# A change to a kernel

A Trainium2 kernel in Tile. Each change is traced through the code before it is run; then its result is given, and at the end why.

## The inputs

From the reference program:

~~~python
kernel_name = 'mk_seq_preln_d4_jaxref_r8_30f0a4'
~~~

The reference program's inputs, by name, type and shape:

~~~text
L0_attn_x: float32 [16, 256, 128]
L0_attn_gamma: float32 [128]
L0_attn_w_q: float32 [128, 1024]
L0_attn_w_kv: float32 [128, 2048]
L0_attn_null_kv: float32 [16, 4, 64]
L0_attn_q_scale: float32 [64]
L0_attn_k_scale: float32 [64]
L0_attn_w_out: float32 [1024, 128]
L0_ffn_w1: float32 [128, 512]
L0_ffn_b1: float32 [512]
L0_ffn_w2: float32 [512, 128]
L0_ffn_b2: float32 [128]
L1_attn_Wc_down: float32 [128, 64]
L1_attn_Wq_up: float32 [64, 128]
L1_attn_Wkv_up: float32 [64, 16]
L1_attn_Wc_proj: float32 [128, 128]
L1_ffn_w1_w: float32 [512, 128]
L1_ffn_w1_s: float32 [512]
L1_ffn_w2_w: float32 [512, 128]
L1_ffn_w2_s: float32 [512]
L1_ffn_h1_w: float32 [512, 512]
L1_ffn_h1_s: float32 [512]
L1_ffn_h2_w: float32 [512, 512]
L1_ffn_h2_s: float32 [512]
L1_ffn_w3_w: float32 [128, 512]
L1_ffn_w3_s: float32 [128]
L2_attn_W_qkv: float32 [128, 3072]
L2_attn_b_qkv: float32 [3072]
L2_attn_W_out: float32 [1024, 128]
L2_attn_b_out: float32 [128]
L2_ffn_gate_w: float32 [8, 128]
L2_ffn_gate_b: float32 [8]
L2_ffn_w1: float32 [8, 512, 128]
L2_ffn_b1: float32 [8, 512]
L2_ffn_w2: float32 [8, 128, 512]
L2_ffn_b2: float32 [8, 128]
L3_attn_w_in: float32 [384, 128]
L3_attn_b_in: float32 [384]
L3_attn_w_out: float32 [128, 128]
L3_attn_b_out: float32 [128]
L3_ffn_W_r: float32 [128, 128]
L3_ffn_W_k: float32 [128, 128]
L3_ffn_W_v: float32 [128, 128]
L3_ffn_mu_r: float32 [128]
L3_ffn_mu_k: float32 [128]
~~~

## The kernel

This version passes the check below. Parts that the changes do not touch are left out, as marked.

~~~python
import math
from contextlib import ExitStack
import concourse.bass as bass
import concourse.tile as tile
from concourse import mybir
from concourse.masks import make_identity
from concourse._compat import with_exitstack
F32 = mybir.dt.float32
U32 = mybir.dt.uint32
AF = mybir.ActivationFunctionType
ALU = mybir.AluOpType
AX = mybir.AxisListType
P = 128
B, T, D = 16, 256, 128
NH = 16
# ... lines 16 to 33 left out
def _offsets(spec):
    at, o = {}, 0
    for name, n in spec:
        at[name] = (o, o + n)
# ... lines 38 to 40 left out
def preln_d4_kernel(ctx: ExitStack, tc: tile.TileContext, x_in, vecs, rows, bv2, nullk, nullv,
                    wa0, wlat, wb1, wa2, wb2, gatew, moeb2, wa3, out):
    nc = tc.nc
    PSUM = bass.MemoryType.PSUM
    cp = ctx.enter_context(tc.tile_pool(name="const", bufs=1))
    xp = ctx.enter_context(tc.tile_pool(name="x", bufs=1))
    wp = ctx.enter_context(tc.tile_pool(name="weights", bufs=1))
    lnp = ctx.enter_context(tc.tile_pool(name="ln", bufs=2))
    pss = ctx.enter_context(tc.tile_pool(name="ps_s", bufs=4, space=PSUM))
    pst = ctx.enter_context(tc.tile_pool(name="ps_t", bufs=3, space=PSUM))
    pso = ctx.enter_context(tc.tile_pool(name="ps_o", bufs=1, space=PSUM))
    def bank(pool, tag):
        return pool.tile([P, 512], F32, tag=tag, name=tag)
# ... lines 54 to 62 left out
    def load(spec, src, tag, parts=P, by=1):
        at, n = _offsets(spec)
        t = wp.tile([parts, n], F32, tag=tag, name=f"w_{tag}")
        for a, z in at.values():
            step = max(1024, (z - a) // by)
# ... lines 68 to 94 left out
    ident = cp.tile([P, P], F32, tag="ident", name="ident")
# ... lines 96 to 107 left out
    def causal(tag, window):
        m = cp.tile([P, 384], F32, tag=tag, name=tag)
        nc.gpsimd.memset(m, 0.0)
        nc.gpsimd.affine_select(out=m[:, 0:128], in_=m[:, 0:128], compare_op=ALU.is_ge, fill=NEG,
                                base=0, pattern=[[-1, 128]], channel_multiplier=1)
        nc.gpsimd.affine_select(out=m[:, 128:384], in_=m[:, 128:384], compare_op=ALU.is_ge, fill=NEG,
                                base=128, pattern=[[-1, 256]], channel_multiplier=1)
        if window:
# ... lines 116 to 130 stand in the diff
            dve(n)
# ... lines 132 to 156 stand in the diff
            nc.tensor.transpose(ps[:, i * P:(i + 1) * P], xn[:, i, :], ident)
        return ps
    def mm(o, lhsT, rhs, start=True, stop=True, **kw):
        nc.tensor.matmul(o, lhsT, rhs, start=start, stop=stop, **kw)
    def x_of(b):
        return xg[b // 2][:, (b % 2) * 2:(b % 2) * 2 + 2, :]
    def tok_major_add(b, y):
        nc.vector.tensor_tensor(x_of(b), y[:, 0:256].rearrange("p (c d) -> p c d", d=D), x_of(b), ALU.add)
        dve(256)
    def to_xnT(pool, xn, nt, gamma=None):
        ps = transposed(xn, nt)
        xnT = pool.tile([P, nt * P], F32, tag="xnT", name="xnT")
        if gamma is not None:
            act(xnT, ps[:, 0:nt * P], AF.Copy, nt * P, scale=gamma)
# ... lines 171 to 245 stand in the diff
        o_ps = bank(pso, "o")
        for pair in range(2):
            for k, (kc, q0, at) in enumerate(blocks):
                for j in range(2):
                    hj = 2 * pair + j
                    h = 4 * u + hj
                    mm(o_ps[j * 64:j * 64 + 64, pair * 256 + q0:pair * 256 + 256], V[:, kc, h * 64:(h + 1) * 64],
                       pT[:, hj, at:at + 256 - q0], k == 0 and pair == 0, k == len(blocks) - 1,
                       skip_group_check=True)
        evac(OT[:, 2 * u:2 * u + 2, :], o_ps.rearrange("p (c q) -> p c q", c=2))
    def wide_out(b, tiles, w_out, more=None):
        y = bank(pst, "t")
        OT = tiles["OT"]
        for qc in range(2):
            for c in range(8):
                mm(y[:, qc * P:(qc + 1) * P], OT[:, c, qc * P:(qc + 1) * P], w_out[:, c * D:(c + 1) * D],
                   c == 0, c == 7 and more is None)
            if more is not None:
                more(y, qc)
        tok_major_add(b, y)
    def narrow_keys(pool, KT):
        KM = pool.tile([P, 4, 256], F32, tag="KM", name="KM")
# ... lines 268 to 275 stand in the diff
            r = slice(32 * g, 32 * g + 32)
            if u == 0:
# ... lines 278 to 308 stand in the diff
        qc = 0 if u == 0 else 1
        for k in range(4):
            hh, kc = (k, 0) if u == 0 else (2 * u - 2 + k // 2, k % 2)
            a = (256 if hh == 3 else 0) + qc * P
            for g in range(4):
                mm(o_ps[32 * g:32 * g + 32, a:a + P], st["V"](kc, g, hh), pT[:, k, g * P:(g + 1) * P],
                   u == 0 and k == 0, u == 2 and k == 3, skip_group_check=True)
        if u == 2:
            oT = pool.tile([P, 512], F32, tag="oT", name="oT")
            evac(oT, o_ps)
            st["oT"] = oT
    def narrow_out1(pool, b, st):
        t = bank(pst, "t")
        for i in range(4):
            nc.tensor.transpose(t[:, i * P:(i + 1) * P], st["oT"][:, i * P:(i + 1) * P], ident)
        t5 = t.rearrange("p (s q g r) -> p s q g r", s=2, q=2, g=4)
        rs = pool.tile([P, 2, 4, 4], F32, tag="rsum", name="rsum")
        o_sb = pool.tile([P, 2, 4, 4, 8], F32, tag="o_sb", name="o_sb")
        for q in range(2):
            nc.vector.reciprocal(rs[:, q, :, 0:3], t5[:, 0, q, :, 24:27])
            nc.vector.reciprocal(rs[:, q, :, 3:4], t5[:, 1, q, :, 24:25])
            nc.vector.tensor_tensor(o_sb[:, q, :, 0:3, :],
                                    t5[:, 0, q, :, 0:24].rearrange("p g (h d) -> p g h d", d=8),
                                    rs[:, q, :, 0:3].unsqueeze(3).broadcast_to([P, 4, 3, 8]), ALU.mult)
            nc.vector.tensor_tensor(o_sb[:, q, :, 3, :], t5[:, 1, q, :, 0:8],
                                    rs[:, q, :, 3:4].broadcast_to([P, 4, 8]), ALU.mult)
            dve(460)
        st["o_sb"] = o_sb
    def narrow_out2(pool, b, st):
        t = bank(pst, "t")
        for qc in range(2):
            nc.tensor.transpose(t[:, qc * P:(qc + 1) * P],
                                st["o_sb"][:, qc].rearrange("p g h d -> p (g h d)"), ident)
        st["yT"] = pool.tile([P, 256], F32, tag="yT", name="yT")
        evac(st["yT"], t[:, 0:256], 256)
    def narrow_out3(b, st, w_out):
        y = bank(pst, "t")
        for qc in range(2):
            mm(y[:, qc * P:(qc + 1) * P], st["yT"][:, qc * P:(qc + 1) * P], w_out)
        tok_major_add(b, y)
    with tc.tile_pool(name="a0c", bufs=1) as ac, tc.tile_pool(name="a0", bufs=2) as ap:
        wqkv = w0[:, w0_at["qkv"][0]:w0_at["qkv"][1]]
# ... lines 351 to 356 left out
        bias = ac.tile([P, NH, 258], F32, tag="bias", name="bias")
# ... lines 358 to 360 left out
        kqs = ac.tile([P, 1], F32, tag="kqs", name="kqs")
        nc.vector.scalar_tensor_tensor(kqs, vec("qs"), 8.0, vec("ks"), ALU.mult, ALU.mult)
        nsq = ac.tile([16, 2, 64], F32, tag="nsq", name="nsq")
        nc.vector.tensor_tensor(nsq, nk_raw, nk_raw, ALU.mult)
        nss = ac.tile([16, 2], F32, tag="nss", name="nss")
        nc.vector.tensor_reduce(nss, nsq, AX.X, ALU.add)
        nc.vector.tensor_scalar(nss, nss, 1e-24, None, ALU.max)
        rsqrt(nss, 2)
        nkn = ac.tile([16, 2, 64], F32, tag="nkn", name="nkn")
        nc.vector.tensor_tensor(nkn, nk_raw, nss.unsqueeze(2).broadcast_to([16, 2, 64]), ALU.mult)
        nk_ps = bank(pst, "t")
        nc.tensor.transpose(nk_ps[:, 0:16], nkn.rearrange("p j d -> p (j d)"), ident[0:16, 0:16])
        nkT = ac.tile([P, 8, 2], F32, tag="nkT", name="nkT")
        nc.vector.tensor_scalar(nkT.rearrange("p c n -> p (c n)"), nk_ps[:, 0:16], kqs, None, ALU.mult)
        nv_ps = bank(pst, "t")
        for c in range(8):
            mm(nv_ps[0:32, 0:D], nv_sb[:, c, :], wout[:, c * D:(c + 1) * D], c == 0, c == 7)
# ... lines 378 to 386 stand in the diff
            V = ap.tile([P, 2, 1024], F32, tag="V", name="V")
            pn = ap.tile([P, 2, 16, 2], F32, tag="pn", name="pn")
# ... lines 389 to 462 stand in the diff
                nc.tensor.transpose(t[0:32, qc * P:(qc + 1) * P],
                                    st["pn"][:, qc].rearrange("p h n -> p (h n)"), ident)
            st["pnT"] = ap.tile([32, 256], F32, tag="pnT", name="pnT")
            evac(st["pnT"], t[0:32, 0:256], 256)
# ... lines 467 to 473 stand in the diff
            x = xg[g]
            xnT = to_xnT(fp, layernorm(x, 4), 4)
            nc.gpsimd.tensor_tensor(x, x, row_over("f0b2", 4), ALU.add)
            hT = fp.tile([P, 4, 512], F32, tag="hT", name="hT")
            for c in range(4):
                ps = bank(pss, "s")
                mm(ps, w0[:, o1 + c * P:o1 + (c + 1) * P], xnT)
                nc.scalar.activation(hT[:, c, :], ps, AF.Gelu, bias=vec("f0b1", c))
            y = bank(pst, "t")
            for i in range(4):
                for c in range(4):
                    mm(y[:, i * P:(i + 1) * P], hT[:, c, i * P:(i + 1) * P],
                       w0[:, o2 + c * D:o2 + (c + 1) * D], c == 0, c == 3)
            nc.vector.tensor_tensor(x, y.rearrange("p (c d) -> p c d", d=D), x, ALU.add)
    with tc.tile_pool(name="a1c", bufs=1) as ac, tc.tile_pool(name="a1", bufs=2) as ap:
        mask1 = causal("mask1", False)
        wdown = w0[:, w0_at["down"][0]:w0_at["down"][1]]
        wproj = w0[:, w0_at["proj"][0]:w0_at["proj"][1]]
        lq, lk, lv = wl_at["q"], wl_at["k"], wl_at["v"]
        ones1 = ac.tile([P, 4, 32], F32, tag="ones1", name="ones1")
        nc.gpsimd.memset(ones1, 0.0)
# ... lines 495 to 503 stand in the diff
            mm(ps[0:64, 0:256], wdown, xnT)
            lat = ap.tile([64, 256], F32, tag="lat", name="lat")
            evac(lat, ps[0:64, 0:256], 256)
            yield
            QT = ap.tile([P, 256], F32, tag="QT", name="QT")
            KT = ap.tile([P, 256], F32, tag="KT", name="KT")
            ps = bank(pst, "t")
            mm(ps[:, 0:256], wl[:, lq[0]:lq[1]], lat)
            mm(ps[:, 256:512], wl[:, lk[0]:lk[1]], lat)
            act(QT, ps[:, 0:256], AF.Copy, 256, scale=1.0 / math.sqrt(8.0))
            evac(KT, ps[:, 256:512], 256)
            st.update(QT=QT, KM=narrow_keys(ap, KT))
            yield
            V = ap.tile([P, 2, 4, 32], F32, tag="V", name="V")
            ps = bank(pst, "t")
            for i in range(2):
                mm(ps[:, i * P:(i + 1) * P], lat[:, i * P:(i + 1) * P], wl[:, lv[0]:lv[1]])
            nc.vector.tensor_tensor(V, ps[:, 0:256].rearrange("p (c h d) -> p c h d", c=2, h=4),
                                    ones1.unsqueeze(1).broadcast_to([P, 2, 4, 32]), ALU.add)
# ... lines 523 to 538 stand in the diff
        for g in range(8):
            x = xg[g]
            xnT = to_xnT(fp, layernorm(x, 4), 4)
            hT = fp.tile([P, 4, 512], F32, tag="hT", name="hT")
            for c in range(4):
                pa = bank(pss, "s")
                mm(pa, w1[:, at["w1"] + c * P:at["w1"] + (c + 1) * P], xnT)
                pb = bank(pss, "s")
                mm(pb, w1[:, at["w2"] + c * P:at["w2"] + (c + 1) * P], xnT)
                sl = fp.tile([P, 512], F32, tag="silu", name="silu")
                nc.scalar.activation(sl, pa, AF.Silu, scale=vec("f1s1", c))
                nc.vector.scalar_tensor_tensor(hT[:, c, :], pb, vec("f1s2", c), sl, ALU.mult, ALU.mult)
            for name, s in (("h1", "f1h1"), ("h2", "f1h2")):
                nT = fp.tile([P, 4, 512], F32, tag=name, name=name)
                for o in range(4):
                    ps = bank(pss, "s")
                    for c in range(4):
                        a = at[name] + c * 512 + o * P
                        mm(ps, w1[:, a:a + P], hT[:, c, :], c == 0, c == 3)
                    nc.scalar.activation(nT[:, o, :], ps, AF.Gelu, scale=vec(s, o))
                hT = nT
            y = bank(pst, "t")
            for i in range(4):
                for c in range(4):
                    a = at["w3"] + c * D
                    mm(y[:, i * P:(i + 1) * P], hT[:, c, i * P:(i + 1) * P], w1[:, a:a + D],
                       c == 0, c == 3)
            ys = fp.tile([P, 4, D], F32, tag="ys", name="ys")
            nc.vector.tensor_tensor(ys, y.rearrange("p (c d) -> p c d", d=D), row_over("f1s3", 4), ALU.mult)
            nc.gpsimd.tensor_tensor(x, x, ys, ALU.add)
    w3, w3_at = load(WB2, wb2, "wB")
    with tc.tile_pool(name="a2c", bufs=1) as ac, tc.tile_pool(name="a2", bufs=2) as ap:
        bv = ac.tile([P, 1024], F32, tag="bv", name="bv")
        nc.scalar.dma_start(out=bv, in_=bv2.broadcast_to([P, 1024]))
# ... lines 573 to 582 stand in the diff
            V = ap.tile([P, 2, 1024], F32, tag="V", name="V")
            st.update(QT=QT, KT=KT, V=V)
            yield
            for c in range(8):
                ps = bank(pst, "t")
                mm(ps[:, 0:256], wqkv[:, c * P:(c + 1) * P], xnT)
                mm(ps[:, 256:512], wqkv[:, 1024 + c * P:1024 + (c + 1) * P], xnT)
                nc.vector.tensor_scalar(QT[:, c, :], ps[:, 0:256], vec("a2bq", c), 0.125, ALU.add, ALU.mult)
                dve(320)
                act(KT[:, c, :], ps[:, 256:512], AF.Identity, 256, bias=vec("a2bk", c))
                yield
            for i in range(2):
                for c in range(2):
                    ps = bank(pst, "t")
                    mm(ps, xnT[:, i * P:(i + 1) * P], wqkv[:, 2048 + c * 512:2048 + (c + 1) * 512])
                    nc.vector.tensor_tensor(V[:, i, c * 512:(c + 1) * 512], ps,
                                            bv[:, c * 512:(c + 1) * 512], ALU.add)
# ... lines 600 to 618 stand in the diff
        for g in range(8):
            x = xg[g]
            xnT = to_xnT(fp, layernorm(x, 4), 4)
            lg_ps = bank(pso, "o")
            for i in range(4):
                mm(lg_ps[:, i * 8:(i + 1) * 8], xnT[:, i * P:(i + 1) * P], gw_sb)
            lg = fp.tile([P, 4, 8], F32, tag="lg", name="lg")
            nc.vector.tensor_tensor(lg, lg_ps[:, 0:32].rearrange("p (c e) -> p c e", e=8),
                                    row_over("gb", 4), ALU.add)
# ... lines 628 to 645 left out
            for e in range(8):
# ... lines 647 to 657 left out
                for i in range(4):
                    for c in range(4):
                        a = e2 + (e * 4 + c) * D
                        mm(y[:, i * P:(i + 1) * P], hT[:, c, i * P:(i + 1) * P], w3[:, a:a + D],
                           c == 0, c == 3)
                for i in range(4):
                    nc.vector.scalar_tensor_tensor(x[:, i, :], y[:, i * P:(i + 1) * P], oh[:, i, e:e + 1],
                                                   x[:, i, :], ALU.mult, ALU.add)
    with tc.tile_pool(name="a3c", bufs=1) as ac, tc.tile_pool(name="a3", bufs=2) as ap:
        mask3 = causal("mask3", True)
        at = {k: a for k, (a, _) in w4_at.items()}
        VP = []
        for k in range(2):
            t = ac.tile([P, 2, 4, 4, 32], F32, tag=f"VP{k}", name=f"VP{k}")
            nc.gpsimd.memset(t, 0.0)
            for hh in range(4):
# ... lines 674 to 683 stand in the diff
            KT = ap.tile([P, 256], F32, tag="KT", name="KT")
            ps = bank(pst, "t")
            mm(ps[:, 0:256], w4[:, at["q"]:at["q"] + P], xnT)
            mm(ps[:, 256:512], w4[:, at["k"]:at["k"] + P], xnT)
            nc.vector.tensor_scalar(QT, ps[:, 0:256], vec("a3bq"), 1.0 / math.sqrt(8.0), ALU.add, ALU.mult)
            act(KT, ps[:, 256:512], AF.Identity, 256, bias=vec("a3bk"))
            dve(320)
            st.update(QT=QT, KM=narrow_keys(ap, KT))
            yield
            V = ap.tile([P, 2, D], F32, tag="V", name="V")
            ps = bank(pst, "t")
            for i in range(2):
                mm(ps[:, i * P:(i + 1) * P], xnT[:, i * P:(i + 1) * P], w4[:, at["v"]:at["v"] + D])
            nc.vector.tensor_tensor(V, ps[:, 0:256].rearrange("p (c d) -> p c d", d=D),
                                    row_over("a3bv", 2), ALU.add)
            dve(256)
            vp = VP[b % 2]
            V4 = V.rearrange("p c (g h d) -> p c g h d", g=4, h=4)
            for hh in range(4):
                a = 8 * (hh % 3)
# ... lines 704 to 719 stand in the diff
            ps = transposed(layernorm(x, 4), 4)
            xs = fp.tile([P, 2, 257], F32, tag="xs", name="xs")
            nc.gpsimd.memset(xs[:, :, 0:1], 0.0)
            evac(xs[:, :, 1:257], ps.rearrange("p (b t) -> p b t", b=2))
# ... lines 724 to 728 left out
            nc.vector.scalar_tensor_tensor(xk, df, vec("muk"), prev, ALU.mult, ALU.add)
            nc.vector.scalar_tensor_tensor(xr, df, vec("mur"), prev, ALU.mult, ALU.add)
            k_ps = bank(pss, "s")
            mm(k_ps, w4[:, at["fk"]:at["fk"] + D], xk.rearrange("p b t -> p (b t)"))
# ... lines 733 to 750 left out
def _pack(i):
# ... lines 752 to 754 left out
    def chunks(w):
# ... lines 756 to 801 left out
def kernel(**inputs):
# ... lines 803 to 809 left out
    for name, a in _pack({k: _np.asarray(v) for k, v in inputs.items()}).items():
        arrays[f"in_{name}_dram"] = a
        args.append(nc.dram_tensor(f"in_{name}_dram", a.shape, _mybir.dt.from_np(a.dtype), kind="ExternalInput").ap())
    args.append(nc.dram_tensor("out_0_dram", (B, T, D), F32, kind="ExternalOutput").ap())
# ... lines 814 to 817 left out
~~~

## The check

Each version is built for the chip and then run in the instruction-level simulator with its race detector on. The run must end, and the outputs must be finite and agree with the reference within bounds. A version can fail by a data race, a semaphore race, a deadlock, NaN or inf, wrong values, a read of memory that it has not written, or a refusal by the build. The simulator fills memory that was never written with NaN and refuses most reads of bytes that still belong to an earlier tile. Tile gives a tile its slot at its first write; tiles of one tag take their slots in the order in which the code first writes them, while other ready work may be reordered; a deadlock over slots is found when the kernel is built.

## Change 1, to the kernel above

~~~diff
--- before.py
+++ after.py
@@ -116,15 +116,14 @@
             nc.gpsimd.affine_select(out=m[:, 128:384], in_=m[:, 128:384], compare_op=ALU.is_ge,
                                     fill=NEG, base=0, pattern=[[1, 256]], channel_multiplier=-1)
         return m
-    PE_ORDER = {mybir.EngineType.PE}
     load_ns = {"act": 0.0, "dve": 0.0}
     def act(out_ap, in_ap, func, n, **kw):
-        load_ns["act"] += n / 1.2 + 150 + (93 if "accum_out" in kw else 0)
+        load_ns["act"] += n / 1.2 + 70 + (93 if "accum_out" in kw else 0)
         return nc.scalar.activation(out_ap, in_ap, func, **kw)
     def dve(n):
-        load_ns["dve"] += n / 0.96 + 70
+        load_ns["dve"] += n * 1.04 + 70
     def evac(out_ap, in_ap, n=512):
-        if load_ns["act"] + n / 1.2 <= load_ns["dve"] + n / 0.96:
+        if load_ns["act"] + n / 1.2 <= load_ns["dve"] + n * 1.04:
             load_ns["act"] += n / 1.2 + 60
             nc.scalar.copy(out_ap, in_ap)
         else:
@@ -132,25 +131,30 @@
             nc.vector.tensor_copy(out_ap, in_ap)
     def rsqrt(t, n):
         nc.gpsimd.tensor_tensor(t, t, mhalf[:t.shape[0]].broadcast_to([t.shape[0], n]), ALU.pow)
-    def layernorm(src, nt, times=1):
+    def ln_stats(src, nt, times=1):
         st = lnp.tile([P, 4, 6], F32, tag="ln_st", name="ln_st", bufs=3)
         mv = lnp.tile([P, 4, 2], F32, tag="ln_mv", name="ln_mv", bufs=3)
         rs = lnp.tile([P, 4], F32, tag="ln_rs", name="ln_rs", bufs=3)
-        xn = lnp.tile([P, 4, D], F32, tag="ln_xn", name="ln_xn")
         for i in range(nt):
             nc.vector.bn_stats(st[:, i, :], src[:, i, :])
             nc.vector.bn_aggr(mv[:, i, :], st[:, i, :])
-            dve(280)
+            dve(200)
         if times == 1:
             nc.gpsimd.tensor_scalar(rs[:, 0:nt], mv[:, 0:nt, 1], LN_EPS, 1.0, ALU.add, ALU.mult)
         else:
             nc.gpsimd.tensor_scalar(rs[:, 0:nt], mv[:, 0:nt, 1], 1.0 + LN_EPS, LN_EPS * LN_EPS, ALU.mult, ALU.add)
         rsqrt(rs[:, 0:nt], nt)
+        return mv, rs
+    def ln_apply(src, nt, stats):
+        mv, rs = stats
+        xn = lnp.tile([P, 4, D], F32, tag="ln_xn", name="ln_xn")
         for i in range(nt):
             nc.vector.tensor_scalar(xn[:, i, :], src[:, i, :], mv[:, i, 0:1], rs[:, i:i + 1],
                                     ALU.subtract, ALU.mult)
             dve(180)
         return xn
+    def layernorm(src, nt, times=1):
+        return ln_apply(src, nt, ln_stats(src, nt, times))
     def transposed(xn, nt):
         ps = bank(pst, "t")
         for i in range(nt):
@@ -171,75 +175,84 @@
         else:
             evac(xnT, ps[:, 0:nt * P], nt * P)
         return xnT
-    def run(prep, scores, turns, products, finish, nu, lag, steps):
-        todo, ready, kept = [], {}, {}
+    def run(prep, finish, scores, first, second, late, turn, products, nu, lag=2):
+        state, units, todo = {}, {}, []
         total = B * nu
-        for _ in prep(0, ready.setdefault(0, {})):
+        for _ in prep(0, state.setdefault(0, {})):
             pass
-        with tc.manual_schedule(engines=PE_ORDER):
+        with tc.manual_schedule():
             for n in range(total + lag):
+                b, u = divmod(n, nu)
+                m = n - lag
                 if n < total:
-                    b, u = divmod(n, nu)
                     if u == 0 and b + 1 < B:
-                        todo += list_steps(prep(b + 1, ready.setdefault(b + 1, {})), steps)
-                    left = nu - u
-                    kept[n] = scores(b, u, ready[b])
-                else:
-                    left = 1
-                share = -(-len(todo) // left) if left else len(todo)
-                m = n - lag
-                if m < 0:
-                    for _ in range(share):
+                        gen = prep(b + 1, state.setdefault(b + 1, {}))
+                        todo += [lambda gen=gen: next(gen)] * prep.steps
+                    units[n] = scores(b, u, state[b])
+                for k in range(4):
+                    if n < total:
+                        first(units[n], k)
+                    if m >= 0:
+                        turn(units[m], k)
+                    left = 4 * (nu - u) - k - 1 if n < total else 1
+                    for _ in range(-(-len(todo) // max(left, 1))):
                         todo.pop(0)()
-                    continue
-                b, u = divmod(m, nu)
-                chunks = turns(b, u, ready[b], kept[m])
-                for k, chunk in enumerate(chunks):
-                    chunk()
-                    want = share * (k + 1) // len(chunks) - share * k // len(chunks)
-                    for _ in range(want):
-                        todo.pop(0)()
-                products(b, u, ready[b], kept.pop(m))
-                if u == nu - 1:
-                    st = ready.pop(b)
-                    todo[:0] = [lambda b=b, st=st, f=f: f(b, st) for f in finish]
+                    if n < total:
+                        second(units[n], k)
+                    if late is not None:
+                        late(units.get(n), units.get(n - 1), k)
+                if m >= 0:
+                    mb, mu = divmod(m, nu)
+                    products(units.pop(m))
+                    if mu == nu - 1:
+                        st = state.pop(mb)
+                        todo[:0] = [lambda f=f, b=mb, st=st: f(b, st) for f in finish]
             for f in todo:
                 f()
-    def list_steps(gen, count):
-        return [lambda: next(gen, None) for _ in range(count)]
-    def wide_scores(pool, u, widths, K, softmax):
+    def counted(n):
+        def mark(f):
+            f.steps = n
+            return f
+        return mark
+    def wide_scores(pool, u, widths, st):
         sums = pool.tile([P, 8], F32, tag="sums", name="sums", bufs=4)
         rs = pool.tile([P, 8], F32, tag="rsum", name="rsum", bufs=4)
-        n = widths[-1][1]
-        probs = pool.tile([P, 4, n], F32, tag="probs", name="probs", bufs=2)
+        probs = pool.tile([P, 4, widths[-1][1]], F32, tag="probs", name="probs", bufs=3)
+        banks = []
         for pair in range(2):
             s = [bank(pss, "s"), bank(pss, "s")]
+            banks += s
             for qc, (a, z) in enumerate(widths):
                 for j in range(2):
                     r = slice(j * 64, j * 64 + 64)
                     hp = 2 * u + pair
-                    mm(s[j][:, a:z], K["QT"][r, hp, qc * P:(qc + 1) * P], K["KT"][r, hp, 0:z - a])
-            for j in range(2):
-                softmax(4 * u + 2 * pair + j, s[j], probs[:, 2 * pair + j, :],
-                        sums[:, (2 * pair + j) * 2:(2 * pair + j) * 2 + 2])
+                    mm(s[j][:, a:z], st["QT"][r, hp, qc * P:(qc + 1) * P], st["KT"][r, hp, 0:z - a])
+        return dict(u=u, st=st, s=banks, probs=probs, sums=sums, rs=rs, nm={})
+    def wide_late(widths, after=None):
+        def late(unit, before, k):
+            pair, un = (0, unit) if k == 3 else (1, before) if k == 1 else (0, None)
+            if un is None:
+                return
             c = slice(pair * 4, pair * 4 + 4)
-            nc.vector.reciprocal(rs[:, c], sums[:, c])
+            nc.vector.reciprocal(un["rs"][:, c], un["sums"][:, c])
             dve(4)
             for j in range(2):
+                pr = un["probs"][:, 2 * pair + j, :]
                 for qc, (a, z) in enumerate(widths):
-                    k = (2 * pair + j) * 2 + qc
-                    nc.gpsimd.tensor_scalar(probs[:, 2 * pair + j, a:z], probs[:, 2 * pair + j, a:z],
-                                            rs[:, k:k + 1], 1.0, ALU.mult, ALU.mult)
-        return probs
-    def wide_turns(pool, probs, starts):
-        pT = pool.tile([P, 4, len(starts) * P], F32, tag="pT", name="pT", bufs=1)
-        def turn(hj):
-            t = bank(pst, "t")
-            for i, s in enumerate(starts):
-                nc.tensor.transpose(t[:, i * P:(i + 1) * P], probs[:, hj, s:s + P], ident)
-            evac(pT[:, hj, :], t[:, 0:len(starts) * P], len(starts) * P)
-        return pT, [lambda hj=hj: turn(hj) for hj in range(4)]
-    def wide_products(pool, u, tiles, pT, blocks, bufs):
+                    i = (2 * pair + j) * 2 + qc
+                    nc.gpsimd.tensor_scalar(pr[:, a:z], pr[:, a:z], un["rs"][:, i:i + 1], 1.0, ALU.mult, ALU.mult)
+            if pair == 1 and after is not None:
+                after(un)
+        return late
+    def wide_turn(pool, un, hj, starts):
+        if hj == 0:
+            un["pT"] = pool.tile([P, 4, len(starts) * P], F32, tag="pT", name="pT", bufs=1)
+        t = bank(pst, "t")
+        for i, s in enumerate(starts):
+            nc.tensor.transpose(t[:, i * P:(i + 1) * P], un["probs"][:, hj, s:s + P], ident)
+        evac(un["pT"][:, hj, :], t[:, 0:len(starts) * P], len(starts) * P)
+    def wide_products(pool, un, blocks, bufs):
+        u, tiles, pT = un["u"], un["st"], un["pT"]
         if u == 0:
             tiles["OT"] = pool.tile([P, 8, 256], F32, tag="OT", name="OT", bufs=bufs)
         V, OT = tiles["V"], tiles["OT"]
@@ -268,8 +281,7 @@
         nc.gpsimd.tensor_tensor(KM, KT.unsqueeze(1).broadcast_to([P, 4, 256]),
                                 owner.unsqueeze(2).broadcast_to([P, 4, 256]), ALU.mult)
         return KM
-    def narrow_scores(pool, u, st, mask):
-        probs = pool.tile([P, 4, 512], F32, tag="probs", name="probs", bufs=3)
+    def narrow_scores(pool, u, st):
         QT, KM = st["QT"], st["KM"]
         s = [bank(pss, "s") for _ in range(4)]
         for g in range(4):
@@ -278,31 +290,31 @@
                 mm(s[g], QT[r, 0:128], KM[r, :, 0:128])
             else:
                 mm(s[g], QT[r, 128:256], KM[r, 2 * u - 2:2 * u, :])
-        nh, w = (4, 128) if u == 0 else (2, 256)
-        m = mask[:, 0:128] if u == 0 else mask[:, 128:384]
+        probs = pool.tile([P, 4, 512], F32, tag="probs", name="probs", bufs=3)
+        return dict(u=u, st=st, s=s, probs=probs, nm={})
+    def narrow_first(pool, un, g, mask):
+        nh, w = (4, 128) if un["u"] == 0 else (2, 256)
+        m = mask[:, 0:128] if un["u"] == 0 else mask[:, 128:384]
+        nm = un["nm"][g] = pool.tile([P, 4], F32, tag="nm", name="nm", bufs=12)
+        for j in range(nh):
+            c = slice(j * w, (j + 1) * w)
+            nc.vector.tensor_tensor_reduce(un["probs"][:, g, c], un["s"][g][:, c], m, -1.0, 3.0e38,
+                                           ALU.add, ALU.min, nm[:, j:j + 1])
+            dve(w)
+    def narrow_second(un, g):
+        nh, w = (4, 128) if un["u"] == 0 else (2, 256)
+        for j in range(nh):
+            c = slice(j * w, (j + 1) * w)
+            act(un["probs"][:, g, c], un["probs"][:, g, c], AF.Exp, w + 120, bias=un["nm"][g][:, j:j + 1], scale=-1.0)
+    def narrow_turn(pool, un, k):
+        if k == 0:
+            un["pT"] = pool.tile([P, 4, 512], F32, tag="pT", name="pT", bufs=1)
+        t = bank(pst, "t")
         for g in range(4):
-            mx = pool.tile([P, 4], F32, tag="mx", name="mx", bufs=8)
-            nm = pool.tile([P, 4], F32, tag="nm", name="nm", bufs=8)
-            for j in range(nh):
-                c = slice(j * w, (j + 1) * w)
-                nc.vector.tensor_tensor_reduce(probs[:, g, c], s[g][:, c], m, 1.0, -3.0e38, ALU.add, ALU.max,
-                                               mx[:, j:j + 1])
-                dve(w)
-            nc.vector.tensor_scalar(nm[:, 0:nh], mx[:, 0:nh], -1.0, None, ALU.mult)
-            dve(4)
-            for j in range(nh):
-                c = slice(j * w, (j + 1) * w)
-                act(probs[:, g, c], probs[:, g, c], AF.Exp, w + 40, bias=nm[:, j:j + 1])
-        return probs
-    def narrow_turns(pool, u, probs):
-        pT = pool.tile([P, 4, 512], F32, tag="pT", name="pT", bufs=2)
-        def turn(k):
-            t = bank(pst, "t")
-            for g in range(4):
-                nc.tensor.transpose(t[:, g * P:(g + 1) * P], probs[:, g, k * P:(k + 1) * P], ident)
-            evac(pT[:, k, :], t)
-        return pT, [lambda k=k: turn(k) for k in range(4)]
-    def narrow_products(pool, u, st, pT):
+            nc.tensor.transpose(t[:, g * P:(g + 1) * P], un["probs"][:, g, k * P:(k + 1) * P], ident)
+        evac(un["pT"][:, k, :], t)
+    def narrow_products(pool, un):
+        u, st, pT = un["u"], un["st"], un["pT"]
         if u == 0:
             st["o"] = bank(pso, "o")
         o_ps = st["o"]
@@ -378,9 +390,12 @@
         nv_out = ac.tile([32, D], F32, tag="nv_out", name="nv_out")
         nc.vector.tensor_copy(nv_out, nv_ps[0:32, 0:D])
         parts0 = ((0, 130), (130, 388))
-        steps_of = 22
+        @counted(22)
         def prep(b, st):
-            xn = layernorm(x_of(b), 2, times=2)
+            stats = ln_stats(x_of(b), 2, times=2)
+            yield
+            xn = ln_apply(x_of(b), 2, stats)
+            yield
             xnT = to_xnT(ap, xn, 2, gamma=vec("gamma"))
             QT = ap.tile([P, 8, 256], F32, tag="QT", name="QT")
             KT = ap.tile([P, 8, 258], F32, tag="KT", name="KT")
@@ -389,74 +404,96 @@
             st.update(QT=QT, KT=KT, V=V, pn=pn)
             nc.gpsimd.tensor_copy(KT[:, :, 0:2], nkT)
             ss = ap.tile([P, 4, 16], F32, tag="ss", name="ss")
-            raws = []
-            yield
-            for i in range(2):
-                for which in range(2):
-                    n = 2 * i + which
-                    raw = ap.tile([P, 1024], F32, tag=f"raw{n}", name=f"raw{n}", bufs=1)
-                    raws.append(raw)
-                    for c in range(2):
-                        ps = bank(pst, "t")
-                        mm(ps, xnT[:, i * P:(i + 1) * P],
-                           wqkv[:, (2 * which + c) * 512:(2 * which + c + 1) * 512])
-                        half = raw[:, c * 512:(c + 1) * 512]
-                        evac(half, ps)
-                        sq = ap.tile([P, 512], F32, tag="sq", name="sq", bufs=1)
-                        act(sq, half, AF.Square, 552)
-                        nc.vector.tensor_reduce(ss[:, n, c * 8:(c + 1) * 8],
-                                                sq.rearrange("p (h d) -> p h d", d=64), AX.X, ALU.add)
-                        dve(512)
-                        if c == 1:
-                            nc.vector.tensor_scalar(ss[:, n, :], ss[:, n, :], 1e-24, None, ALU.max)
-                            rsqrt(ss[:, n, :], 16)
-                            raw3 = raw.rearrange("p (h d) -> p h d", d=64)
-                            nc.vector.tensor_tensor(raw3, raw3,
-                                                    ss[:, n, :].unsqueeze(2).broadcast_to([P, 16, 64]), ALU.mult)
-                            dve(1050)
-                        yield
-            for i in range(2):
-                for c in range(2):
-                    ps = bank(pst, "t")
-                    mm(ps, xnT[:, i * P:(i + 1) * P], wqkv[:, 2048 + c * 512:2048 + (c + 1) * 512])
-                    evac(V[:, i, c * 512:(c + 1) * 512], ps)
-                    yield
-            for i in range(2):
-                for which in range(2):
-                    raw = raws[2 * i + which]
-                    for c in range(0, 8, 4):
-                        t = bank(pst, "t")
-                        for k in range(4):
-                            nc.tensor.transpose(t[:, k * P:(k + 1) * P],
-                                                raw[:, (c + k) * P:(c + k + 1) * P], ident)
-                        t3 = t.rearrange("p (c q) -> p c q", c=4)
-                        if which == 0:
-                            evac(QT[:, c:c + 4, i * P:(i + 1) * P], t3)
-                        else:
-                            act(KT[:, c:c + 4, 2 + i * P:2 + (i + 1) * P], t3, AF.Copy, 512, scale=kqs)
-                        yield
+            raws = [ap.tile([P, 1024], F32, tag=f"raw{n}", name=f"raw{n}", bufs=1) for n in range(4)]
+            yield
+            def project(n, c):
+                i, which = divmod(n, 2)
+                ps = bank(pst, "t")
+                mm(ps, xnT[:, i * P:(i + 1) * P], wqkv[:, (2 * which + c) * 512:(2 * which + c + 1) * 512])
+                half = raws[n][:, c * 512:(c + 1) * 512]
+                evac(half, ps)
+                sq = ap.tile([P, 512], F32, tag="sq", name="sq", bufs=2)
+                act(sq, half, AF.Square, 540)
+                return sq
+            def sums(n, c, sq):
+                nc.vector.tensor_reduce(ss[:, n, c * 8:(c + 1) * 8], sq.rearrange("p (h d) -> p h d", d=64),
+                                        AX.X, ALU.add)
+                dve(512)
+                if c == 1:
+                    nc.vector.tensor_scalar(ss[:, n, :], ss[:, n, :], 1e-24, None, ALU.max)
+                    rsqrt(ss[:, n, :], 16)
+            def scaled(n, c):
+                r = raws[n][:, c * 512:(c + 1) * 512].rearrange("p (h d) -> p h d", d=64)
+                nc.vector.tensor_tensor(r, r, ss[:, n, c * 8:(c + 1) * 8].unsqueeze(2).broadcast_to([P, 8, 64]),
+                                        ALU.mult)
+                dve(512)
+            def values(k):
+                i, c = divmod(k, 2)
+                ps = bank(pst, "t")
+                mm(ps, xnT[:, i * P:(i + 1) * P], wqkv[:, 2048 + c * 512:2048 + (c + 1) * 512])
+                evac(V[:, i, c * 512:(c + 1) * 512], ps)
+            def turned(n, c):
+                i, which = divmod(n, 2)
+                t = bank(pst, "t")
+                for k in range(4):
+                    nc.tensor.transpose(t[:, k * P:(k + 1) * P], raws[n][:, (4 * c + k) * P:(4 * c + k + 1) * P], ident)
+                t3 = t.rearrange("p (c q) -> p c q", c=4)
+                if which == 0:
+                    evac(QT[:, 4 * c:4 * c + 4, i * P:(i + 1) * P], t3)
+                else:
+                    act(KT[:, 4 * c:4 * c + 4, 2 + i * P:2 + (i + 1) * P], t3, AF.Copy, 540, scale=kqs)
+            for n in range(4):
+                sq0 = project(n, 0)
+                if n >= 2:
+                    turned(n - 2, 0)
+                yield
+                sq1 = project(n, 1)
+                sums(n, 0, sq0)
+                if n >= 2:
+                    turned(n - 2, 1)
+                yield
+                values(n)
+                sums(n, 1, sq1)
+                if n >= 1:
+                    scaled(n - 1, 0)
+                yield
+                if n >= 1:
+                    scaled(n - 1, 1)
+            turned(2, 0)
+            yield
+            turned(2, 1)
+            yield
+            scaled(3, 0)
+            yield
+            scaled(3, 1)
+            yield
+            turned(3, 0)
+            yield
+            turned(3, 1)
+            yield
+            yield
         def scores(b, u, st):
-            def softmax(h, s, pr, sums):
-                mx = ap.tile([P, 2], F32, tag="mx", name="mx", bufs=4)
-                nm = ap.tile([P, 2], F32, tag="nm", name="nm", bufs=4)
-                for qc, (a, z) in enumerate(parts0):
-                    nc.vector.tensor_tensor_reduce(pr[:, a:z], s[:, a:z], bias[:, h, 258 - (z - a):258],
-                                                   1.0, -3.0e38, ALU.add, ALU.max, mx[:, qc:qc + 1])
-                    dve(z - a)
-                nc.vector.tensor_scalar(nm, mx, -1.0, None, ALU.mult)
-                dve(2)
-                for qc, (a, z) in enumerate(parts0):
-                    act(pr[:, a:z], pr[:, a:z], AF.Exp, z - a + 40, bias=nm[:, qc:qc + 1],
-                        accum_out=sums[:, qc:qc + 1])
-            probs = wide_scores(ap, u, parts0, st, softmax)
+            return wide_scores(ap, u, parts0, st)
+        def first(un, k):
+            nm = un["nm"][k] = ap.tile([P, 2], F32, tag="nm", name="nm", bufs=8)
             for qc, (a, z) in enumerate(parts0):
-                nc.gpsimd.tensor_copy(st["pn"][:, qc, 4 * u:4 * u + 4, :], probs[:, :, a:a + 2])
-            return probs
-        def turns(b, u, st, probs):
-            st["pT"], chunks = wide_turns(ap, probs, (2, 132, 260))
-            return chunks
-        def products(b, u, st, probs):
-            wide_products(ap, u, st, st["pT"], ((0, 0, 0), (1, P, 256)), 1)
+                nc.vector.tensor_tensor_reduce(un["probs"][:, k, a:z], un["s"][k][:, a:z],
+                                               bias[:, 4 * un["u"] + k, 258 - (z - a):258],
+                                               -1.0, 3.0e38, ALU.add, ALU.min, nm[:, qc:qc + 1])
+                dve(z - a)
+        def second(un, k):
+            pr = un["probs"][:, k, :]
+            for qc, (a, z) in enumerate(parts0):
+                i = 2 * k + qc
+                act(pr[:, a:z], pr[:, a:z], AF.Exp, z - a + 110, bias=un["nm"][k][:, qc:qc + 1], scale=-1.0,
+                    accum_out=un["sums"][:, i:i + 1])
+        def nulls_kept(un):
+            for qc, (a, z) in enumerate(parts0):
+                nc.gpsimd.tensor_copy(un["st"]["pn"][:, qc, 4 * un["u"]:4 * un["u"] + 4, :], un["probs"][:, :, a:a + 2])
+        def turn(un, k):
+            wide_turn(ap, un, k, (2, 132, 260))
+        def products(un):
+            wide_products(ap, un, ((0, 0, 0), (1, P, 256)), 1)
         def out_nulls(b, st):
             t = bank(pst, "t")
             for qc in range(2):
@@ -467,7 +504,7 @@
         def out_y(b, st):
             wide_out(b, st, wout, lambda y, qc: mm(y[:, qc * P:(qc + 1) * P],
                                                    st["pnT"][:, qc * P:(qc + 1) * P], nv_out, False, True))
-        run(prep, scores, turns, products, (out_nulls, out_y), 4, 1, steps_of)
+        run(prep, (out_nulls, out_y), scores, first, second, wide_late(parts0, nulls_kept), turn, products, 4)
     with tc.tile_pool(name="f0", bufs=2) as fp:
         o1, o2 = w0_at["w1"][0], w0_at["w2"][0]
         for g in range(8):
@@ -495,9 +532,12 @@
         for hh in range(4):
             c = 24 + (hh if hh < 3 else 0)
             nc.gpsimd.memset(ones1[:, hh, c:c + 1], 1.0)
-        steps_of = 4
+        @counted(6)
         def prep(b, st):
-            xn = layernorm(x_of(b), 2)
+            stats = ln_stats(x_of(b), 2)
+            yield
+            xn = ln_apply(x_of(b), 2, stats)
+            yield
             xnT = to_xnT(ap, xn, 2)
             yield
             ps = bank(pst, "t")
@@ -523,16 +563,10 @@
             dve(256)
             st["V"] = lambda kc, g, hh: V[:, kc, hh, :]
             yield
-        def scores(b, u, st):
-            return narrow_scores(ap, u, st, mask1)
-        def turns(b, u, st, probs):
-            st["pT", u], chunks = narrow_turns(ap, u, probs)
-            return chunks
-        def products(b, u, st, probs):
-            narrow_products(ap, u, st, st.pop(("pT", u)))
-        run(prep, scores, turns, products,
-            (lambda b, st: narrow_out1(ap, b, st), lambda b, st: narrow_out2(ap, b, st),
-             lambda b, st: narrow_out3(b, st, wproj)), 3, 1, steps_of)
+        run(prep, (lambda b, st: narrow_out1(ap, b, st), lambda b, st: narrow_out2(ap, b, st),
+                   lambda b, st: narrow_out3(b, st, wproj)),
+            lambda b, u, st: narrow_scores(ap, u, st), lambda un, k: narrow_first(ap, un, k, mask1),
+            narrow_second, None, lambda un, k: narrow_turn(ap, un, k), lambda un: narrow_products(ap, un), 3)
     w2, w2_at = load(WA2, wa2, "wA")
     with tc.tile_pool(name="f1", bufs=2) as fp:
         at = {k: a for k, (a, _) in w1_at.items()}
@@ -573,10 +607,13 @@
         wqkv = w2[:, w2_at["qkv"][0]:w2_at["qkv"][1]]
         wout2 = w2[:, w2_at["out"][0]:w2_at["out"][1]]
         parts2 = ((0, 256), (256, 512))
-        steps_of = 13
+        @counted(15)
         def prep(b, st):
-            xn = layernorm(x_of(b), 2)
+            stats = ln_stats(x_of(b), 2)
+            yield
+            xn = ln_apply(x_of(b), 2, stats)
             nc.gpsimd.tensor_tensor(x_of(b), x_of(b), row_over("a2bo", 2), ALU.add)
+            yield
             xnT = to_xnT(ap, xn, 2)
             QT = ap.tile([P, 8, 256], F32, tag="QT", name="QT")
             KT = ap.tile([P, 8, 256], F32, tag="KT", name="KT")
@@ -600,19 +637,23 @@
                     dve(512)
                     yield
         def scores(b, u, st):
-            def softmax(h, s, pr, sums):
-                nm = ap.tile([P, 2], F32, tag="nm", name="nm", bufs=4)
-                nc.vector.tensor_reduce(nm, s.rearrange("p (q k) -> p q k", q=2), AX.X, ALU.max, negate=True)
+            return wide_scores(ap, u, parts2, st)
+        def first(un, k):
+            for h in ((0, 1), (2,), (3,), ())[k]:
+                nm = un["nm"][h] = ap.tile([P, 2], F32, tag="nm", name="nm", bufs=8)
+                nc.vector.tensor_reduce(nm, un["s"][h].rearrange("p (q k) -> p q k", q=2), AX.X, ALU.max, negate=True)
                 dve(512)
+        def second(un, k):
+            for h in ((0, 1), (2,), (3,), ())[k]:
                 for qc, (a, z) in enumerate(parts2):
-                    act(pr[:, a:z], s[:, a:z], AF.Exp, 256, bias=nm[:, qc:qc + 1], accum_out=sums[:, qc:qc + 1])
-            return wide_scores(ap, u, parts2, st, softmax)
-        def turns(b, u, st, probs):
-            st["pT"], chunks = wide_turns(ap, probs, (0, 256, 128, 384))
-            return chunks
-        def products(b, u, st, probs):
-            wide_products(ap, u, st, st["pT"], ((0, 0, 0), (1, 0, 256)), 2)
-        run(prep, scores, turns, products, (lambda b, st: wide_out(b, st, wout2),), 4, 1, steps_of)
+                    i = 2 * h + qc
+                    act(un["probs"][:, h, a:z], un["s"][h][:, a:z], AF.Exp, 330, bias=un["nm"][h][:, qc:qc + 1],
+                        accum_out=un["sums"][:, i:i + 1])
+        def turn(un, k):
+            wide_turn(ap, un, k, (0, 256, 128, 384))
+        def products(un):
+            wide_products(ap, un, ((0, 0, 0), (1, 0, 256)), 2)
+        run(prep, (lambda b, st: wide_out(b, st, wout2),), scores, first, second, wide_late(parts2), turn, products, 4)
     w4, w4_at = load(WA3, wa3, "wA")
     with tc.tile_pool(name="f2", bufs=2) as fp:
         e1, e2 = w3_at["w1"][0], w3_at["w2"][0]
@@ -674,10 +715,13 @@
                 c = 24 + (hh if hh < 3 else 0)
                 nc.gpsimd.memset(t[:, :, :, hh, c:c + 1], 1.0)
             VP.append(t)
-        steps_of = 3
+        @counted(5)
         def prep(b, st):
-            xn = layernorm(x_of(b), 2)
+            stats = ln_stats(x_of(b), 2)
+            yield
+            xn = ln_apply(x_of(b), 2, stats)
             nc.gpsimd.tensor_tensor(x_of(b), x_of(b), row_over("a3bo", 2), ALU.add)
+            yield
             xnT = to_xnT(ap, xn, 2)
             yield
             QT = ap.tile([P, 256], F32, tag="QT", name="QT")
@@ -704,16 +748,10 @@
                 nc.gpsimd.tensor_copy(vp[:, :, :, hh, a:a + 8], V4[:, :, :, hh, :])
             st["V"] = lambda kc, g, hh: vp[:, kc, g, hh, :]
             yield
-        def scores(b, u, st):
-            return narrow_scores(ap, u, st, mask3)
-        def turns(b, u, st, probs):
-            st["pT", u], chunks = narrow_turns(ap, u, probs)
-            return chunks
-        def products(b, u, st, probs):
-            narrow_products(ap, u, st, st.pop(("pT", u)))
-        run(prep, scores, turns, products,
-            (lambda b, st: narrow_out1(ap, b, st), lambda b, st: narrow_out2(ap, b, st),
-             lambda b, st: narrow_out3(b, st, w4[:, at["out"]:at["out"] + D])), 3, 1, steps_of)
+        run(prep, (lambda b, st: narrow_out1(ap, b, st), lambda b, st: narrow_out2(ap, b, st),
+                   lambda b, st: narrow_out3(b, st, w4[:, at["out"]:at["out"] + D])),
+            lambda b, u, st: narrow_scores(ap, u, st), lambda un, k: narrow_first(ap, un, k, mask3),
+            narrow_second, None, lambda un, k: narrow_turn(ap, un, k), lambda un: narrow_products(ap, un), 3)
     with tc.tile_pool(name="f3", bufs=2) as fp:
         for g in range(8):
             x = xg[g]
~~~

### Trace

1. The hunks in order.
 - Helpers: cost constants of `act`, `dve` and `evac` change, which moves evacuations between ScalarE and VectorE. `layernorm` splits into `ln_stats` and `ln_apply`, tags unchanged.
 - `run`: `tc.manual_schedule()` loses `engines=PE_ORDER`, the lag becomes 2, and prep steps are popped inside a k loop.
 - Wide helpers: `probs` goes from 2 to 3 buffers, and normalising moves to `late`. `pT` is one buffer.
 - Narrow helpers: the scores are negated with a min, `nm` has 12 buffers, `mx` is gone, and `pT` goes from 2 to 1.
 - a0: prep is reordered into `project`, `sums`, `scaled`, `values`, `turned`; `sq` has 2 buffers.
 - a1, a2, a3: prep gains one or two yields and the new `run` call.

2. Negated softmax. `tensor_tensor_reduce(..., m, -1.0, 3.0e38, ALU.add, ALU.min, nm)` stores -(s+m) and its minimum, which is -max. `AF.Exp` with `scale=-1.0` and `bias=nm` computes exp(s+m-max). Each partition has its own `[P,1]` bias, so the values are those of the old form. In a2, `negate=True` and the unnegated scores remain. These agree.

3. Step counts. `next(gen)` has no default, so too few yields would raise. For a0: 2 yields for statistics and apply, 1 after `raws`, 12 in the n loop, then 2, 2, 2 and a last 1, giving 22 = `counted(22)`. For a2: 3+8+4 = 15. For a1: 2+1+1+1+1 = 6. For a3: 2+1+1+1 = 5. All match.

4. Do raw halves get scaled before they are turned? `scaled(0,0)` runs at n=1 and `scaled(0,1)` at the start of the next step, then `turned(0,0)` follows at n=2. `scaled(2,1)` precedes `turned(2,0)`, and `scaled(3,*)` precedes `turned(3,*)`. `sums(n,1)` always precedes `scaled(n,0)`. The data order holds.

5. `late`. At k=3 of iteration n, pair 0 of unit n is normalised; heads 0 and 1 were written by `second` at k=0 and 1 (a2: both at k=0). At k=1 of iteration n+1, pair 1 follows. `turn(units[m], k)` comes at iteration n+2, after both. At n=total, `units.get(total)` is None and `units.get(total-1)` still gets its k=1 call. `nulls_kept` runs then, before `out_nulls`. `probs` unit n needs the slot of n-3, whose last transpose is in iteration n-1. Three slots suffice.

6. Score banks. `scores(n)` writes four "s" banks, and the previous four are last read by `first` (a2: `second`) in iteration n-1. In program order the readers come first, so 4 buffers hold.

7. Is any two-buffer prep tile now written ahead of its old reader? Candidate: a0's `V = ap.tile([P, 2, 1024], F32, tag="V", name="V")`, in a pool of `bufs=2`. Take b=1, iteration n=4. `todo` is empty, because at n=3, k=3 the divisor is max(0,1)=1 and everything is popped. `prep(2)` adds 22 steps.
 - k=0: left=15, ceil(22/15)=2 pops: `ln_stats`, `ln_apply`.
 - k=1: left=14, ceil(20/14)=2: `to_xnT` with the setup, `project(0,0)`.
 - k=2: left=13, ceil(18/13)=2: `project(0,1)`, then `values(0)`.
 `values(0)` is the first write of V(2): `evac(V[:, i, c * 512:(c + 1) * 512], ps)`. It needs the slot of V(0), since V(1) holds the other and is still to be used.

8. Who reads V(0) last? `wide_products` for unit 3, called through `products(units.pop(m))` with m=n-2=3, so at the end of iteration n=5. Unit 2's products, at the end of iteration 4, also come after the write. In the old code the lag was 1, so unit 3's products came at the end of iteration 4, while V steps were the tenth to thirteenth of 22 with about six popped in that iteration. The old order left room; the new one does not.

9. Could the V evacuation simply be postponed past the products? With PE_ORDER only TensorE was pinned, and others could be reordered. Now `tc.manual_schedule()` names no engines; taken as pinning all of them, ScalarE and VectorE follow the code too. Suppose the evacuation is on VectorE: behind it stand `first(units[4], 3)`, which frees the banks `scores` of unit 5 needs. TensorE stops at unit 5's scores and never reaches unit 3's products. Cycle closed.

10. Suppose instead it is on ScalarE. Behind it queue every `AF.Square`, `AF.Exp` and any evacuation given to ScalarE. The blocked one keeps a "t" bank of 3. `values(1)`, the ninth step, in n=5 at k=0, is a second blocked V write, on either engine. If on VectorE, it holds up `first(units[5],1)` and the later VectorE evacuations of `turn(units[3], k)`. If on ScalarE, it takes a second "t" bank, and `turn(units[3], k)` must get all four `pT` evacuations through; `evac` balances by load, so one landing on ScalarE stops `products(3)`. Either way unit 3's products wait on something queued behind a write that waits on them.

11. The other phases. a1: 6 steps over 12 turns, one each; V is the sixth, popped at n=3b+1, k=1, while V(b-1) is last read at the end of n=3b+1. That is the same cycle shape. a3: `vp = VP[b % 2]` is one fixed tile; batch b+1 overwrites it by `nc.gpsimd.tensor_copy(vp...)` at n=3b+1, k=0, before batch b-1's last products read it in code order, so a wrong-value fault is there as well. a2: the first V write is the twelfth of 15 steps, which falls in iteration 4b+2, after the products of 4b+1, and is sound.

12. Other tiles of a0. `KT` of b+1 is written in iteration 4b and KT of b-1 was last read by scores at 4b-1. `OT`, one buffer: `out_y` of b-1 is popped by k=1 of iteration 4b+2, ahead of that iteration's products. `pT` with one buffer is rewritten by `turn(...,0)` after the preceding products. All close. SBUF grows by 6208 B for `probs` and 2048 B for `sq` in a0; the constants are left out, so no total can be formed.

13. Weighing. The a3 overwrite would give wrong values, but a0 comes earlier, and a slot cycle is found when the kernel is built. The two-slot V of a0, written in iteration 4b and freed only in iteration 4b+1, is the fault expected to be met first: a deadlock. The remaining doubts are the unseen space total and how strictly the manual schedule pins the other engines.

Verdict before the run: it deadlocks (chance of passing: 4 in 100).

### Result

The version deadlocked.

~~~text
DeadlockException: Deadlock detected!
Tile w_wA_13121 (needed by I-13122, InstDMACopy from kernel.py::69) is waiting for a slot of tag 'wA' of pool 'weights' (bufs=1); all of that tag's slots are held by w_wA_94.
Tile w_wB_14120 (needed by I-14121, InstDMACopy from kernel.py::69) is waiting for a slot of tag 'wB' of pool 'weights' (bufs=1); all of that tag's slots are held by w_wB_113.
Tile V_800 (needed by I-838, InstTensorCopy from kernel.py::128) is waiting for a slot of tag 'V' (without tag= or offset=, a tile's tag is its name) of pool 'a0' (bufs=2); all of that tag's slots are held by V_218, V_394.
If the tiles on a line above must be live at the same time, raise bufs= for their tag or give some of them another tag.
  line 852, in kernel: with _tile.TileContext(nc) as tc:
~~~

## Trying a fix

Steps 7 to 9 found it: `V_800` is a0's third `V`, `V_218` and `V_394` hold both slots, and `InstTensorCopy` I-838 is the blocked `values(0)` evacuation on VectorE. The `wA` and `wB` lines wait downstream. Step 11 names the same slip in a1 and a3; both are mended.

~~~diff
--- before.py
+++ after.py
@@ -453,5 +453,4 @@
                     turned(n - 2, 1)
                 yield
-                values(n)
                 sums(n, 1, sq1)
                 if n >= 1:
@@ -463,8 +462,11 @@
             yield
             turned(2, 1)
+            values(0)
             yield
             scaled(3, 0)
+            values(1)
             yield
             scaled(3, 1)
+            values(2)
             yield
             turned(3, 0)
@@ -472,4 +474,5 @@
             turned(3, 1)
             yield
+            values(3)
             yield
         def scores(b, u, st):
@@ -555,5 +558,5 @@
             st.update(QT=QT, KM=narrow_keys(ap, KT))
             yield
-            V = ap.tile([P, 2, 4, 32], F32, tag="V", name="V")
+            V = ap.tile([P, 2, 4, 32], F32, tag="V", name="V", bufs=3)
             ps = bank(pst, "t")
             for i in range(2):
@@ -709,5 +712,5 @@
         at = {k: a for k, (a, _) in w4_at.items()}
         VP = []
-        for k in range(2):
+        for k in range(3):
             t = ac.tile([P, 2, 4, 4, 32], F32, tag=f"VP{k}", name=f"VP{k}")
             nc.gpsimd.memset(t, 0.0)
@@ -742,5 +745,5 @@
                                     row_over("a3bv", 2), ALU.add)
             dve(256)
-            vp = VP[b % 2]
+            vp = VP[b % 3]
             V4 = V.rearrange("p c (g h d) -> p c g h d", g=4, h=4)
             for hh in range(4):
~~~

In a0, 15 of 22 steps are popped by the end of iteration 4b+1, where the old `V` is freed; `values(0)` is now step 17, in 4b+2. The count stays 22 and a0 needs no space. The third buffers cost 1024 B in a1 and 4096 B in a3, and free their predecessors in time. The unseen space totals and a second hidden fault remain, which weigh less than the checked order. Chance of passing: 83 in 100.

The patched version passed the check.

The run confirms that these edits together pass, though not on a chip; the a1 and a3 buffers were not tested alone. The patch cures the fault, giving up the early V projections, 1024 B in a1 and 4096 B in a3. No further place shows. One reading in the cause is false: "evacuation on VectorE". The message's `kernel.py::128` is `nc.scalar.copy`, so the blocked copy is on ScalarE.

## Why change 1 failed

The rule that decides is the builder's: a tile waits for a free slot at its first write, and with `tc.manual_schedule()` naming no engine, work queued behind that write on its engine waits too. The build's message shows the slot wait. Before the change, lag 1 and V as steps 10 to 13 of 22 put the release first, and `PE_ORDER` pinned only TensorE.

On a chip. The build stops while the instructions are being ordered, so no program exists and nothing reaches a chip.

The trace in hindsight. The forecast before the first run was right, by the real cause: steps 7 and 8 decided it, and step 9's reading of the manual schedule carried it. One false phrase, in step 1: "gains one or two yields"; a1, a2 and a3 each gain two (4 to 6, 13 to 15, 3 to 5).

Steps 9 and 10 left the engine open. With the copy on ScalarE, step 10 stopped at a `pT` evacuation that might land there. It missed `sums`: the next `AF.Square`, in `project(1, 0)`, queues behind the copy, and `sums(1, 0, sq0)` on VectorE waits for it. Both engines are then held before iteration 5, so the `pT` evacuations of `turn(units[3], k)` cannot run on either, and unit 3's products never come.

Step 11's a1 cycle and a3 overwrite recount correctly but were not run by themselves. The patched version has neither: a third buffer in each phase goes to batch b+1, and its last reader belongs to batch b-2. Step 13's space doubt is settled: the patched version takes the same tiles in a0 and more in a1 and a3, and it fits.

To carry over. When a change raises the lag of a software pipeline or moves preparation steps earlier, find for each double-buffered tile the iteration of batch b+1's first write and of batch b-1's last read. With all engines held to code order, a write that comes before that read deadlocks if the read needs work queued behind the write. Placing the write after the read cures it, and so does a third buffer if batch b-2's last read comes before the write. In fixed tiles taken in turn, such as `VP`, there is no slot to wait for, and the early write overwrites data that is still to be read.
